# A change to a kernel

A Trainium2 kernel in raw Bass. Each change is traced through the code before it is run; then its result is given, and at the end why.

## The inputs

From the reference program:

~~~python
kernel_name = 'mk_conv_preact_d1_conv_nhwc256_5d8b51'
_drawn_inputs = setup_inputs
def setup_inputs(seed: int = 0):
    np.random.seed(seed)
    _w = jnp.asarray
    def _rec_inputs():
        import jax
        import jax.numpy as jnp
        _gk = jax.random.key(seed)
        x = -0.0003929 + 0.9999 * jax.random.normal(jax.random.fold_in(_gk, 1), (2, 128, 256, 256), jnp.float32)
        return x
    x = _rec_inputs()
    def _L0_conv_setup():
        import jax, jax.numpy as jnp
        import numpy as np
        NUM_HEADS = 4
        key = jax.random.key(seed)
        ks = jax.random.split(key, 5)
        B, T, F, C = (2, 128, 256, 256)
        s = 1.0 / np.sqrt(C)
        return {'x': jax.random.normal(ks[0], (B, T, F, C), jnp.float32), 'w_in': jax.random.normal(ks[1], (3 * C, C), jnp.float32) * s, 'b_in': jax.random.normal(ks[2], (3 * C,), jnp.float32) * 0.01, 'w_out': jax.random.normal(ks[3], (C, C), jnp.float32) * s, 'b_out': jax.random.normal(ks[4], (C,), jnp.float32) * 0.01, 'band': 16}
    _L0_conv_all = _L0_conv_setup()
    _L0_conv_in = {k: v for k, v in _L0_conv_all.items() if k in ('w_in', 'b_in', 'w_out', 'b_out', )}
    del _L0_conv_all
    return {
        "x": x,
        "L0_conv_w_in": _L0_conv_in["w_in"],
        "L0_conv_b_in": _L0_conv_in["b_in"],
        "L0_conv_w_out": _L0_conv_in["w_out"],
        "L0_conv_b_out": _L0_conv_in["b_out"],
    }
def setup_inputs(seed=0):
    import zlib
    import numpy as np
    out = dict(_drawn_inputs(seed))
    spreads = {}
    factors = {'L0_conv_b_in': 4.876, 'L0_conv_b_out': 6.043}
    for name, (base, spread) in spreads.items():
        noise = np.random.default_rng([zlib.crc32(name.encode()), seed]).standard_normal(out[name].shape)
        drawn = base * np.exp(spread * noise) if base else spread * noise
        out[name] = jnp.asarray(drawn.astype(out[name].dtype))
    for name, factor in factors.items():
        out[name] = (out[name] * factor).astype(out[name].dtype)
    return out
~~~

## The kernel

This version passes the check below. Parts that the changes do not touch are left out, as marked.

~~~python
from contextlib import ExitStack
import numpy as np
import concourse.bass as bass
from concourse import mybir
from concourse.alu_op_type import AluOpType as ALU
F32 = mybir.dt.float32
F32R = mybir.dt.float32r
ACT = mybir.ActivationFunctionType
AX_X = mybir.AxisListType.X
P = 128
HEADS = 4
BAND = 16
GROUPS = 32
EPS = 1e-5
MASKED = -1e30
QB = 32
KB = 64
XRING = 4
STAT_RING = 4
CHUNK = 4
# ... lines 21 to 25 left out
def constants(seq):
# ... lines 27 to 33 left out
    size = 2 * P // GROUPS
    average = np.kron(np.eye(P // size, dtype=np.float32), np.full((size, size), 1.0 / size, np.float32))
    spread = np.kron(np.eye(GROUPS, dtype=np.float32), np.ones((1, size), np.float32))
    return mask.reshape(P, -1), unit, average, spread
class Row:
    def __init__(self, fixed, turn=None):
        self.fixed, self.turn = fixed, turn
    def __add__(self, n):
        return Row(self.fixed + n, self.turn)
    def __sub__(self, n):
        return self + -n
    def over(self, n):
        if self.turn is None:
            return self.fixed // n
        return self.turn * (XRING // n) + self.fixed // n
    def slot(self, n):
        return self.fixed % n
    def counts(self, per_row=1):
        return (self.over(1) + 1) * per_row
def banded_attention(nc, x, w_in_t, w_out_t, b_in_c, b_out_r, mask_d, unit_d, average_d, spread_d, out):
    B, R, SEQ, C = x.shape
    D = C // HEADS
    KH = C // P
    TT = SEQ // P
    NB = SEQ // QB
    W3 = 3 * C
    ROWS = B * R
    QSCALE = float(D) ** -0.5
    assert (B, HEADS * QB, KH, TT, D, KB) == (2, P, 2, 2, 64, 2 * QB) and 2 * BAND == QB
    HALO = BAND
# ... lines 64 to 74 stand in the diff
        def sb(name, shape, dt=F32):
            return ctx.enter_context(nc.sbuf_tensor(name, shape, dt))
        def psum(name, shape):
            return ctx.enter_context(nc.psum_tensor(name, shape, F32))
        def sem(name):
            return ctx.enter_context(nc.semaphore(name))
        unit = sb("unit", [P, P])
        average = sb("average", [P, P])
        spread = sb("spread", [GROUPS, C])
        lanes_mean = sb("lanes_mean", [P, P])
        mask = sb("mask", [P, NB * KB])
        b_in = sb("b_in", [P, W3 // P])
        bq = sb("bq", [P, KH])
        b_out = sb("b_out", [P, C])
        w_in = sb("w_in", [P, KH, W3])
        w_out = sb("w_out", [P, KH, C])
        w_scaled = sb("w_scaled", [P, KH, W3])
        w_hi = [sb(f"w_hi{b}", [P, KH, W3], F32R) for b in range(B)]
        w_lo = [sb(f"w_lo{b}", [P, KH, W3], F32R) for b in range(B)]
        wo_hi = sb("wo_hi", [P, KH, C], F32R)
        wo_lo = sb("wo_lo", [P, KH, C], F32R)
        stat_x = sb("stat_x", [P, STAT_RING, CHUNK * TT, C])
# ... lines 97 to 111 stand in the diff
        q_sb = sb("q_sb", [P, KH, NB, 2, QB])
        k_sb = sb("k_sb", [P, KH, SEQ])
        v_even = sb("v_even", [P, 2, TT, C])
        v_odd = sb("v_odd", [P, 2, TT, C])
        score = sb("score", [P, NB, KB])
        peak = sb("peak", [P, NB])
        prob = sb("prob", [P, NB * KB])
        probT = sb("probT", [P, 4, HEADS, 2, QB])
        total = sb("total", [P, NB])
        oT = sb("oT", [P, 2, KH, SEQ + HALO], F32R)
        ps_x = psum("ps_x", [P, KH, SEQ])
        ps_qk = psum("ps_qk", [P, 4, SEQ])
        ps_v = psum("ps_v", [P, TT, C])
        ps_s = psum("ps_s", [P, NB, KB])
        ps_p = psum("ps_p", [P, 4, P])
        ps_o = psum("ps_o", [P, KH, SEQ])
# ... lines 128 to 134 stand in the diff
        stat_taken = sem("stat_taken")
        nat_in = [sem(f"nat_in{i}") for i in range(KH)]
        nat_taken = sem("nat_taken")
# ... lines 138 to 143 stand in the diff
        pool_idle = sem("pool_idle")
        x_in = [sem(f"x_in{i}") for i in range(2)]
        x_turned = sem("x_turned")
        xhi_made = sem("xhi_made")
        xlo_made = sem("xlo_made")
        res_made = sem("res_made")
        qk_done = sem("qk_done")
        qk_kept = sem("qk_kept")
        x_wrapped = sem("x_wrapped")
        v_done = sem("v_done")
        v_kept = sem("v_kept")
        v_moved = [sem(f"v_moved{i}") for i in range(2)]
# ... lines 156 to 158 left out
        s_shifted = sem("s_shifted")
        exp_done = sem("exp_done")
        total_made = sem("total_made")
        total_inverted = sem("total_inverted")
        p_made = sem("p_made")
        p_turned = sem("p_turned")
        p_kept = sem("p_kept")
        o_done = sem("o_done")
        ohi_made = sem("ohi_made")
        olo_made = sem("olo_made")
        halo_made = sem("halo_made")
        y_done = sem("y_done")
# ... lines 171 to 195 stand in the diff
            if row.turn is not None:
                eng.sem_inc(idle, 1)
        def exists(row):
            return row.turn is not None or 0 <= row.fixed < ROWS
        def batch_of(row, b):
            return row.fixed // R if row.turn is None else b
        def later(row):
            return row.turn is not None or row.fixed >= 0
        @block.sync
        def _(sp):
            for dst, src in ((unit, unit_d), (average, average_d), (mask, mask_d), (b_in, b_in_c),
                             (b_out, b_out_r), (spread, spread_d)):
                sp.dma_start(dst[:], src).then_inc(consts_in, 16)
            sp.dma_start(w_in[:], w_in_t.rearrange("(k p) n -> p k n", p=P)).then_inc(consts_in, 16)
            sp.dma_start(w_out[:], w_out_t.rearrange("(k p) n -> p k n", p=P)).then_inc(consts_in, 16)
            def load_stat(place, turn_no, wait):
                if wait is not None:
                    sp.wait_ge(stat_turned, wait)
                sp.dma_start(stat_x[:, place].rearrange("p (r t) c -> p r t c", t=TT),
                             x_rows[:, bass.ds(turn_no * CHUNK, CHUNK)]).then_inc(stat_in[place], 16)
            for n in range(STAT_RING):
                load_stat(n, n, None)
            with sp.Fori(0, R // CHUNK // STAT_RING - 1) as turn:
                for n in range(STAT_RING):
                    load_stat(n, turn * STAT_RING + STAT_RING + n, turn * (4 * STAT_RING) + 4 * (n + 1))
            def load_x(row):
                if row.turn is not None or row.fixed >= XRING:
                    sp.wait_ge(x_turned, (row - XRING + 1).counts())
                    sp.wait_ge(res_made, (row - XRING + 1).counts())
                at = row.slot(XRING)
                sp.dma_start(xr[:, at:at + 2], x_rows[:, bass.ds(row.over(1), 2)]).then_inc(
                    x_in[row.slot(XRING) // 2], 16)
            def load_nat(chunk, k):
                sp.dma_start(nat_x[:, k].rearrange("p (r t) c -> p r t c", t=TT),
                             x_rows[:, bass.ds(chunk * -CHUNK + (ROWS - CHUNK), CHUNK), :, P * k:P * (k + 1)]
                             ).then_inc(nat_in[k], 16)
            def next_nat(quarter):
                if quarter.slot(2) == 1 and (quarter.turn is not None or quarter.fixed + CHUNK < R):
                    sp.wait_ge(nat_taken, quarter.counts())
                    load_nat(quarter.over(CHUNK) + 1, quarter.slot(CHUNK) // 2)
            load_x(Row(0))
            load_x(Row(2))
            for k in range(KH):
# ... lines 239 to 252 stand in the diff
                at = row.slot(XRING)
                sp.dma_start(out_rows[:, bass.ds(row.over(1), 1)], res[:, at:at + 1]).then_inc(y_out[at], 16)
            def move_v(row):
                sp.wait_ge(v_kept, row.counts())
                if later(row - 2):
                    sp.wait_ge(o_done, (row - 2).counts())
                h = row.slot(2)
                sp.dma_start(v_odd[QB:P, h], v_even[0:P - QB, h]).then_inc(v_moved[h], 16)
                sp.dma_start(v_odd[0:QB, h, 0], v_even[P - QB:P, h, TT - 1]).then_inc(v_moved[h], 16)
                sp.dma_start(v_odd[0:QB, h, 1], v_even[P - QB:P, h, 0]).then_inc(v_moved[h], 16)
            move_v(Row(0))
            main(sp, step)
            store(Row(ROWS - 1))
            for at in range(XRING):
                sp.wait_ge(y_out[at], 16 * (ROWS // XRING))
        @block.tensor
        def _(pe):
            def mm(o, l, r, start=True, stop=True):
                return pe.matmul(o, l, r, start=start, stop=stop)
            pe.wait_ge(consts_in, 16 * CONSTS)
            def turn_chunk(n, before):
                for bank in range(4):
                    k, u = bank // 2, bank % 2
                    if before is not None:
                        pe.wait_ge(stat_taken, before - 4 + bank + 1)
                    for j in range(4):
                        last = pe.transpose(stat_banks[bank][:, P * j:P * (j + 1)],
                                            stat_x[:, n, 4 * u + j, P * k:P * (k + 1)], unit[:])
                    last.then_inc(stat_turned, 1)
            for n in range(STAT_RING):
                pe.wait_ge(stat_in[n], 16)
                turn_chunk(n, 4 * n if n else None)
            with pe.Fori(0, R // CHUNK // STAT_RING - 1) as turn:
                for n in range(STAT_RING):
                    pe.wait_ge(stat_in[n], turn * 16 + 32)
# ... lines 288 to 318 stand in the diff
                                            xr[:, row.slot(XRING), t, P * k:P * (k + 1)], unit[:])
                last.then_inc(x_turned, 1)
            def three(o, l_hi, l_lo, r_hi, r_lo, k):
# ... lines 322 to 335 stand in the diff
                turned_product(row, b, range(KH), slice(0, SEQ))
            def turned_product(row, b, parts, tokens):
                h = row.slot(2)
                for m in parts:
                    cols = slice(P * m, P * (m + 1))
                    for k in range(KH):
                        last = three(ps_qk[:, m], w_hi[b][:, k, cols], w_lo[b][:, k, cols],
                                     xT[:, h, 0, k, tokens], xT[:, h, 1, k, tokens], k)
# ... lines 344 to 349 stand in the diff
                    cols = slice(HALO + P * t, HALO + P * (t + 1))
                    for k in range(KH):
                        last = three(ps_v[:, t], xT[:, h, 0, k, cols], xT[:, h, 1, k, cols],
                                     w_hi[b][:, k, 2 * C:], w_lo[b][:, k, 2 * C:], k)
                last.then_inc(v_done, 1)
            def window(ap, start, size):
                if start + size <= SEQ:
                    return ap[:, start:start + size]
                n = SEQ - start
                assert n * 2 == size
                return ap.rearrange("p (a b) -> p a b", b=n)[:, ::-(SEQ // n - 1)]
            def scores(row):
                pe.wait_ge(qk_kept, row.counts(QK_STEPS))
                if later(row - 1):
                    pe.wait_ge(s_masked, (row - 1).counts())
                stand_alone(pe, pe_idle, row)
                for blk, (_, k0, place) in enumerate(BLOCKS):
                    for two in range(KH):
                        last = mm(ps_s[2 * QB * two:2 * QB * (two + 1), blk],
                                  q_sb[:, two, place].rearrange("p a b -> p (a b)"),
                                  window(k_sb[:, two], k0, KB))
                last.then_inc(s_done, 1)
            def turn_p(row):
# ... lines 373 to 378 stand in the diff
            def weigh_v(row):
                half = row.slot(2)
                pe.wait_ge(p_kept, row.counts(2))
                pe.wait_ge(v_moved[half], (row.over(2) + 1) * 48)
                if later(row - 1):
                    pe.wait_ge(olo_made, (row - 1).counts(KH))
                stand_alone(pe, pe_idle, row)
                for i in range(4):
                    v, odd = (v_even, 1) if i < 2 else (v_odd, 0)
                    pair = slice(2 * (i % 2), 2 * (i % 2) + 2)
                    for h in range(HEADS):
                        o = ps_o[D * (h % 2):D * (h % 2 + 1), h // 2].rearrange("p (a u q) -> p a u q", u=2, q=QB)
                        last = mm(o[:, pair, odd], v[:, half, i % 2, D * h:D * (h + 1)], probT[:, i, h])
                last.then_inc(o_done, 1)
            def project_out(row):
                pe.wait_ge(halo_made, row.counts())
                if later(row - 1):
                    pe.wait_ge(y_kept, (row - 1).counts())
                for t in range(TT):
                    cols = slice(HALO + P * t, HALO + P * (t + 1))
                    for k in range(KH):
# ... lines 400 to 424 stand in the diff
            main(pe, step)
            weigh_v(Row(ROWS - 1))
# ... lines 427 to 438 stand in the diff
                act.wait_ge(x_turned, row.counts())
                if later(row - 2):
                    act.wait_ge(v_done, (row - 2).counts())
                for k in range(KH):
                    act.activation(xT[:, row.slot(2), 0, k, HALO:], ps_x[:, k], ACT.Identity,
                                   bias=neg_mean[b][:, k:k + 1]).then_inc(xhi_made, 1)
            def keep_k(row):
                act.wait_ge(qk_done, row.over(1) * 4 + KH)
                if later(row - 1):
                    act.wait_ge(s_done, (row - 1).counts())
                for m in range(KH):
                    act.activation(k_sb[:, m], ps_qk[:, KH + m], ACT.Identity,
                                   bias=b_in[:, KH + m:KH + m + 1]).then_inc(qk_kept, 1)
            def keep_q(row, m):
                act.wait_ge(qk_done, row.counts(4))
                for h in range(2):
                    lanes = slice(D * h, D * (h + 1))
                    act.activation(q_sb[lanes, m, :, h], ps_qk[lanes, m].rearrange("p (a b) -> p a b", b=QB),
                                   ACT.Identity, bias=bq[lanes, m:m + 1], scale=QSCALE).then_inc(qk_kept, 1)
            def keep_v(row):
# ... lines 459 to 463 left out
                act.activation(v_even[:, half], ps_v[:], ACT.Identity).then_inc(v_kept, 1)
            def exponent(row):
# ... lines 466 to 468 left out
                act.activation(prob[:], score[:].rearrange("p a b -> p (a b)"), ACT.Exp).then_inc(exp_done, 1)
            def keep_p(row):
# ... lines 471 to 473 left out
                for c in range(2):
                    lanes = slice(KB * c, KB * (c + 1))
                    act.activation(probT[lanes, :, :, c], ps_p[lanes].rearrange("p i (h q) -> p i h q", q=QB),
                                   ACT.Identity).then_inc(p_kept, 1)
            def o_high(row):
                act.wait_ge(o_done, row.counts())
                if later(row - 1):
                    act.wait_ge(y_done, (row - 1).counts())
                for k in range(KH):
                    act.activation(oT[:, 0, k, 0:SEQ], ps_o[:, k], ACT.Identity,
                                   bias=b_in[:, 2 * KH + k:2 * KH + k + 1]).then_inc(ohi_made, 1)
            act.wait_ge(consts_in, 16 * CONSTS)
            act.wait_ge(zeros_set, 3)
            act.activation(bq[:], b_in[:, 0:KH], ACT.Identity, scale=QSCALE).then_inc(bq_made, 1)
# ... lines 488 to 501 stand in the diff
                if later(t - 1):
                    o_high(t - 1)
                if exists(t + 1):
                    keep_q(t + 1, 0)
                if exists(t + 2):
                    x_high(t + 2, batch_of(t + 2, b))
# ... lines 508 to 521 stand in the diff
            def residual(row):
                pool.wait_ge(x_in[row.slot(XRING) // 2], (row.over(XRING) + 1) * 16)
                at = row.slot(XRING)
                if later(row - XRING):
                    pool.wait_ge(y_out[at], row.over(XRING) * 16)
                pool.tensor_tensor(res[:, at], xr[:, at], b_out[:].unsqueeze(1).broadcast_to([P, TT, C]),
                                   ALU.add).then_inc(res_made, 1)
            def halo(row):
                pool.wait_ge(olo_made, row.counts(KH))
                stand_alone(pool, pool_idle, row)
                pool.tensor_copy(oT[:, :, :, SEQ:SEQ + HALO], oT[:, :, :, 0:HALO]).then_inc(halo_made, 1)
            def wrap_x(row):
                pool.wait_ge(xlo_made, row.counts(KH))
                stand_alone(pool, pool_idle, row)
                h = row.slot(2)
                pool.tensor_copy(xT[:, h, :, :, 0:HALO], xT[:, h, :, :, SEQ:SEQ + HALO]).then_inc(x_wrapped, 1)
# ... lines 538 to 544 stand in the diff
                    halo(t - 1)
                if exists(t + 2):
                    residual(t + 2)
            main(pool, step)
            halo(Row(ROWS - 1))
        @block.vector
# ... lines 551 to 562 stand in the diff
                for j in range(GROUPS // 4):
                    at = (GROUPS // 4 * (n % 2) + j) * GS
                    last = dve.bn_stats(nat_moments[:, GROUPS // 4 * n + j, bass.ds(quarter.over(CHUNK), 1)]
                                        .rearrange("p a s -> p (a s)"), nat_x[:, n // 2, :, at:at + GS])
                last.then_inc(nat_taken, 1)
# ... lines 568 to 628 stand in the diff
                    dve.scalar_tensor_tensor(out=xT[:, row.slot(2), 1, k, HALO:], in0=ps_x[:, k],
                                             scalar=neg_mean[b][:, k:k + 1],
                                             in1=xT[:, row.slot(2), 0, k, HALO:].bitcast(F32),
                                             op0=ALU.add, op1=ALU.subtract).then_inc(xlo_made, 1)
            def mask_scores(row):
                dve.wait_ge(s_done, row.counts())
                if later(row - 1):
                    dve.wait_ge(exp_done, (row - 1).counts())
                dve.tensor_tensor(score[:], ps_s[:], mask[:].rearrange("p (a b) -> p a b", b=KB),
                                  ALU.add).then_inc(s_masked, 1)
            def find_peaks(row):
                dve.wait_ge(s_masked, row.counts())
                dve.tensor_reduce(peak[:], score[:], AX_X, ALU.max).then_inc(peak_found, 1)
            def shift_scores(row):
                dve.wait_ge(peak_found, row.counts())
                dve.tensor_tensor(score[:], score[:], peak[:].unsqueeze(2).broadcast_to([P, NB, KB]),
                                  ALU.subtract).then_inc(s_shifted, 1)
            def o_low(row):
                dve.wait_ge(ohi_made, row.counts(KH))
                for k in range(KH):
                    dve.scalar_tensor_tensor(out=oT[:, 1, k, 0:SEQ], in0=ps_o[:, k],
                                             scalar=b_in[:, 2 * KH + k:2 * KH + k + 1],
                                             in1=oT[:, 0, k, 0:SEQ].bitcast(F32),
                                             op0=ALU.add, op1=ALU.subtract).then_inc(olo_made, 1)
            def keep_y(row):
                dve.wait_ge(y_done, row.counts())
                dve.wait_ge(res_made, row.counts())
                at = row.slot(XRING)
                dve.tensor_tensor(res[:, at], ps_y[:], res[:, at], ALU.add).then_inc(y_kept, 1)
            def sum_exps(row):
                dve.wait_ge(exp_done, row.counts())
                dve.tensor_reduce(total[:], prob[:].rearrange("p (a b) -> p a b", b=KB), AX_X,
                                  ALU.add).then_inc(total_made, 1)
                dve.wait_ge(total_made, row.counts())
                dve.reciprocal(total[:], total[:]).then_inc(total_inverted, 1)
            def divide_exps(row):
                dve.wait_ge(total_inverted, row.counts())
                p = prob[:].rearrange("p (a b) -> p a b", b=KB)
                dve.tensor_tensor(p, p, total[:].unsqueeze(2).broadcast_to([P, NB, KB]),
                                  ALU.mult).then_inc(p_made, 1)
            dve.wait_ge(consts_in, 16 * CONSTS)
# ... lines 670 to 682 stand in the diff
                sum_exps(t)
# ... lines 684 to 699 stand in the diff
def kernel(**inputs):
    import concourse.bacc as bacc
    from concourse.bass_utils import run_bass_kernel_spmd
    x = np.ascontiguousarray(inputs["x"])
    b_in, b_out = np.asarray(inputs["L0_conv_b_in"]), np.asarray(inputs["L0_conv_b_out"])
    mask, unit, average, spread = constants(x.shape[2])
    arrays = {
        "x": x,
        "w_in_t": np.ascontiguousarray(np.asarray(inputs["L0_conv_w_in"]).T),
        "w_out_t": np.ascontiguousarray(np.asarray(inputs["L0_conv_w_out"]).T),
        "b_in_c": np.ascontiguousarray(b_in.reshape(-1, P).T),
        "b_out_r": np.ascontiguousarray(np.broadcast_to(b_out, (P, b_out.size))),
        "mask": mask, "unit": unit, "average": average, "spread": spread,
# ... lines 713 to 720 left out
~~~

## The check

Each version is built for the chip and then run in the instruction-level simulator with its race detector on. The run must end, and the outputs must be finite and agree with the reference within bounds. A version can fail by a data race, a semaphore race, a deadlock, NaN or inf, wrong values, a read of memory that it has not written, or a refusal by the build. The simulator fills memory that was never written with NaN and refuses most reads of bytes that still belong to an earlier tile.

## Change 1, to the kernel above

~~~diff
--- before.py
+++ after.py
@@ -64,11 +64,14 @@
     BLOCKS = block_order(SEQ)
     GS = C // GROUPS
     LEAD = CHUNK
-    LOOP0, LOOP0_END = 2, R - 6
+    EARLY = 2
+    LOOP0, LOOP0_END = EARLY, R - 10
     LOOP1, LOOP1_END = R, ROWS - XRING
-    SUMS = R - LEAD
+    GATHER = R - LEAD - EARLY
+    EIGHTHS = {GATHER - 3: (0,), GATHER - 2: (1,), GATHER - 1: (2,), GATHER: (3, 4), GATHER + 1: (5, 6, 7)}
+    MEET, SPREAD, SCALE = GATHER + 2, GATHER + 3, GATHER + 4
     assert (LOOP0_END - LOOP0) % XRING == 0 and (LOOP1_END - LOOP1) % XRING == 0
-    assert LOOP0_END <= SUMS and CHUNK == XRING == 4 and R % (CHUNK * STAT_RING) == 0
+    assert LOOP0_END <= GATHER - 3 and CHUNK == XRING == 4 and R % (CHUNK * STAT_RING) == 0
     x_rows = x.rearrange("b r (t p) c -> p (b r) t c", p=P)
     out_rows = out.rearrange("b r (t p) c -> p (b r) t c", p=P)
     with ExitStack() as ctx:
@@ -97,15 +100,15 @@
         moments = sb("moments", [P, KH, R // 2, 6])
         nat_x = sb("nat_x", [P, KH, CHUNK * TT, P])
         nat_moments = sb("nat_moments", [P, GROUPS, R // CHUNK, 6])
-        nat_sum = sb("nat_sum", [P, 3, GROUPS])
-        nat_mean = sb("nat_mean", [P, GROUPS])
-        nat_off = sb("nat_off", [P, GROUPS, 2 * R // CHUNK])
+        nat_stat = sb("nat_stat", [P, GROUPS, 2])
+        nat_off = sb("nat_off", [P, GROUPS])
         nat_cols = sb("nat_cols", [GROUPS, 2])
         stat = sb("stat", [P, KH, 2])
         neg_mean = [sb(f"neg_mean{b}", [P, KH]) for b in range(B)]
         rstd = sb("rstd", [P, KH])
         t1 = sb("t1", [P, KH])
         t2 = sb("t2", [P, KH])
+        scrap = sb("scrap", [P, 1])
         xr = sb("xr", [P, XRING, TT, C])
         res = sb("res", [P, XRING, TT, C])
         xT = sb("xT", [P, 2, 2, KH, HALO + SEQ], F32R)
@@ -128,7 +131,7 @@
         ps_y = psum("ps_y", [P, TT, C])
         stat_banks = [ps_x[:].rearrange("p a b -> p (a b)"), ps_v[:].rearrange("p a b -> p (a b)"),
                       ps_qk[:, 0:2].rearrange("p a b -> p (a b)"), ps_qk[:, 2:4].rearrange("p a b -> p (a b)")]
-        ps_x_flat = stat_banks[0]
+        ps_small = ps_p[:].rearrange("p a b -> p (a b)")
         consts_in = sem("consts_in")
         stat_in = [sem(f"stat_in{i}") for i in range(STAT_RING)]
         stat_turned = sem("stat_turned")
@@ -138,6 +141,8 @@
         fin_dve = sem("fin_dve")
         fin_pe = sem("fin_pe")
         fin_act = sem("fin_act")
+        table_back = sem("table_back")
+        w_made = sem("w_made")
         zeros_set = sem("zeros_set")
         bq_made = sem("bq_made")
         pe_idle = sem("pe_idle")
@@ -171,25 +176,30 @@
         y_kept = sem("y_kept")
         y_out = [sem(f"y_out{i}") for i in range(XRING)]
         CONSTS = 8
-        MEANS, VARIANCES, DEVIATIONS, WEIGHTS = (3, 26), (7, 27), (12, 32), (16, 36)
+        MEANS, VARIANCES, DEVIATIONS = (3, 21), (7, 22), (11, 26)
+        W_PARTS = [slice(C, 2 * C), slice(0, C), slice(2 * C, W3)]
         QK_STEPS = 3 * KH
         block = ctx.enter_context(nc.Block())
         def main(eng, step):
-            def quarter(t):
-                return t + LEAD if t.turn is not None or t.fixed < SUMS else None
+            def quarters(t):
+                if t.turn is None and t.fixed < EARLY:
+                    return [t + t.fixed + LEAD, t + t.fixed + LEAD + 1]
+                if t.turn is not None or t.fixed < GATHER:
+                    return [t + EARLY + LEAD]
+                return []
             for t in range(LOOP0):
-                step(Row(t), 0, quarter(Row(t)))
+                step(Row(t), 0, quarters(Row(t)))
             with eng.Fori(0, (LOOP0_END - LOOP0) // XRING) as turn:
                 for k in range(XRING):
                     t = Row(LOOP0 + k, turn)
-                    step(t, 0, quarter(t))
+                    step(t, 0, quarters(t))
             for t in range(LOOP0_END, R):
-                step(Row(t), 0, quarter(Row(t)))
+                step(Row(t), 0, quarters(Row(t)))
             with eng.Fori(0, (LOOP1_END - LOOP1) // XRING) as turn:
                 for k in range(XRING):
-                    step(Row(LOOP1 + k, turn), 1, None)
+                    step(Row(LOOP1 + k, turn), 1, [])
             for t in range(LOOP1_END, ROWS):
-                step(Row(t), 1, None)
+                step(Row(t), 1, [])
         def at_step(t, n):
             return t.turn is None and t.fixed == n
         def stand_alone(eng, idle, row):
@@ -239,14 +249,14 @@
                 load_nat(0, k)
             for n in range(LEAD):
                 next_nat(Row(n))
-            def step(t, b, quarter):
+            def step(t, b, quarters):
                 if t.fixed % 2 == 0 and exists(t + XRING):
                     load_x(t + XRING)
                 if exists(t - 1):
                     store(t - 1)
                 if exists(t + 1):
                     move_v(t + 1)
-                if quarter is not None:
+                for quarter in quarters:
                     next_nat(quarter)
             def store(row):
                 sp.wait_ge(y_kept, row.counts())
@@ -288,31 +298,27 @@
                     turn_chunk(n, turn * (4 * STAT_RING) + 4 * (STAT_RING + n))
             def average_groups():
                 pe.wait_ge(fin_dve, 2)
-                mm(ps_x_flat[:, 0:2 * KH], average[:], stat[:].rearrange("p a b -> p (a b)")).then_inc(fin_pe, 1)
+                mm(ps_small[:, 0:2 * KH], average[:], stat[:].rearrange("p a b -> p (a b)")).then_inc(fin_pe, 1)
                 pe.wait_ge(fin_dve, 5)
-                mm(ps_x_flat[:, 8:8 + KH], average[:], t2[:]).then_inc(fin_pe, 1)
+                mm(ps_small[:, 8:8 + KH], average[:], t2[:]).then_inc(fin_pe, 1)
             def average_lanes(t):
-                if at_step(t, SUMS + 1):
-                    pe.wait_ge(fin_dve, 17)
-                    mm(ps_x_flat[:, 0:GROUPS], lanes_mean[:], nat_sum[:, 0])
-                    mm(ps_x_flat[0:GROUPS, 64:65], nat_sum[:, 0], lanes_mean[:, 0:1]).then_inc(fin_pe, 1)
-                if at_step(t, SUMS + 2):
-                    pe.wait_ge(fin_dve, 24)
-                    mm(ps_x_flat[0:GROUPS, 0:1], nat_sum[:, 1], lanes_mean[:, 0:1]).then_inc(fin_pe, 1)
-                    pe.wait_ge(fin_dve, 25)
+                if at_step(t, MEET):
+                    pe.wait_ge(fin_dve, 15)
+                    mm(ps_small[:, 0:GROUPS], lanes_mean[:], nat_stat[:, :, 0])
+                    mm(ps_small[0:GROUPS, 64:65], nat_stat[:, :, 0], lanes_mean[:, 0:1]).then_inc(fin_pe, 1)
+                if at_step(t, SPREAD):
+                    pe.wait_ge(fin_dve, 19)
+                    mm(ps_small[0:GROUPS, 0:1], nat_off[:], lanes_mean[:, 0:1]).then_inc(fin_pe, 1)
+            def spread_groups(t):
+                if at_step(t, SPREAD):
+                    pe.wait_ge(fin_dve, 20)
                     for k in range(KH):
-                        last = mm(ps_x_flat[:, 8 + 2 * k:10 + 2 * k], spread[:, P * k:P * (k + 1)], nat_cols[:])
+                        last = mm(ps_small[:, 8 + 2 * k:10 + 2 * k], spread[:, P * k:P * (k + 1)], nat_cols[:])
                     last.then_inc(fin_pe, 1)
             def turn_x(row):
                 pe.wait_ge(x_in[row.slot(XRING) // 2], (row.over(XRING) + 1) * 16)
                 if later(row - 1):
                     pe.wait_ge(xlo_made, (row - 1).counts(KH))
-                if at_step(row, 0):
-                    pe.wait_ge(fin_dve, VARIANCES[0])
-                if at_step(row, SUMS + 3):
-                    pe.wait_ge(fin_dve, 20)
-                if at_step(row, R):
-                    pe.wait_ge(fin_dve, VARIANCES[1])
                 for k in range(KH):
                     for t in range(TT):
                         last = pe.transpose(ps_x[:, k, P * t:P * (t + 1)],
@@ -322,14 +328,17 @@
                 mm(o, l_hi, r_hi, start=k == 0, stop=False)
                 mm(o, l_hi, r_lo, start=False, stop=False)
                 return mm(o, l_lo, r_hi, start=False, stop=k == KH - 1)
+            def weights_split(row, b, n):
+                if row.turn is None and row.fixed % R == 0:
+                    pe.wait_ge(fin_dve, DEVIATIONS[b] + n)
             def project_k(row, b):
-                if row.turn is None and row.fixed % R == 0:
-                    pe.wait_ge(fin_dve, WEIGHTS[b])
+                weights_split(row, b, 1)
                 pe.wait_ge(xlo_made, row.counts(KH))
                 if later(row - 1):
                     pe.wait_ge(qk_kept, (row - 1).over(1) * QK_STEPS + KH)
                 turned_product(row, b, (KH, KH + 1), slice(HALO, HALO + SEQ))
             def project_q(row, b):
+                weights_split(row, b, 2)
                 pe.wait_ge(x_wrapped, row.counts())
                 if later(row - 1):
                     pe.wait_ge(qk_kept, (row - 1).counts(QK_STEPS))
@@ -344,6 +353,7 @@
                     last.then_inc(qk_done, 1)
             def project_v(row, b):
                 h = row.slot(2)
+                weights_split(row, b, 3)
                 if later(row - 1):
                     pe.wait_ge(v_kept, (row - 1).counts())
                 for t in range(TT):
@@ -373,6 +383,10 @@
                 pe.wait_ge(p_made, row.counts())
                 if later(row - 1):
                     pe.wait_ge(p_kept, (row - 1).counts(2))
+                if at_step(row, MEET):
+                    pe.wait_ge(fin_dve, 17)
+                if at_step(row, SPREAD):
+                    pe.wait_ge(fin_dve, VARIANCES[1])
                 for i in range(4):
                     last = pe.transpose(ps_p[:, i], prob[:, P * i:P * (i + 1)], unit[:])
                 last.then_inc(p_turned, 1)
@@ -400,25 +414,26 @@
                         last = three(ps_y[:, t], oT[:, 0, k, cols], oT[:, 1, k, cols],
                                      wo_hi[:, k], wo_lo[:, k], k)
                 last.then_inc(y_done, 1)
+            turn_x(Row(0))
             average_groups()
-            turn_x(Row(0))
+            turn_x(Row(1))
             project_k(Row(0), 0)
             project_q(Row(0), 0)
             project_v(Row(0), 0)
-            turn_x(Row(1))
-            def step(t, b, quarter):
+            def step(t, b, quarters):
                 scores(t)
                 if exists(t + 1):
                     project_k(t + 1, batch_of(t + 1, b))
                 if later(t - 1):
                     weigh_v(t - 1)
+                average_lanes(t)
                 if exists(t + 1):
                     project_q(t + 1, batch_of(t + 1, b))
-                average_lanes(t)
                 if exists(t + 2):
                     turn_x(t + 2)
                 if exists(t + 1):
                     project_v(t + 1, batch_of(t + 1, b))
+                spread_groups(t)
                 if later(t - 1):
                     project_out(t - 1)
                 turn_p(t)
@@ -427,12 +442,14 @@
             project_out(Row(ROWS - 1))
         @block.scalar
         def _(act):
-            def split_w(b):
+            def deviations(b):
                 act.wait_ge(fin_dve, VARIANCES[b])
                 act.activation(rstd[:], t1[:], ACT.Sqrt).then_inc(fin_act, 1)
-                for k in range(KH):
-                    act.wait_ge(fin_dve, DEVIATIONS[b] + 1 + k)
-                    act.activation(w_hi[b][:, k], w_scaled[:, k], ACT.Identity).then_inc(fin_act, 1)
+            def bring_table():
+                act.activation(scrap[:], b_in[:, 0:1], ACT.Exp).then_inc(table_back, 1)
+            def split_w(b, n):
+                act.wait_ge(w_made, 3 * b + n + 1)
+                act.activation(w_hi[b][:, :, W_PARTS[n]], w_scaled[:, :, W_PARTS[n]], ACT.Identity).then_inc(fin_act, 1)
             def x_high(row, b):
                 if row.turn is None and row.fixed % R == 0:
                     act.wait_ge(fin_dve, MEANS[b])
@@ -488,14 +505,18 @@
             act.wait_ge(bq_made, 1)
             for k in range(KH):
                 act.activation(wo_hi[:, k], w_out[:, k], ACT.Identity).then_inc(fin_act, 1)
-            split_w(0)
             x_high(Row(0), 0)
+            deviations(0)
+            split_w(0, 0)
+            split_w(0, 1)
+            x_high(Row(1), 0)
+            split_w(0, 2)
+            bring_table()
             keep_k(Row(0))
             for m in range(KH):
                 keep_q(Row(0), m)
             keep_v(Row(0))
-            x_high(Row(1), 0)
-            def step(t, b, quarter):
+            def step(t, b, quarters):
                 if exists(t + 1):
                     keep_k(t + 1)
                 exponent(t)
@@ -508,14 +529,18 @@
                 if exists(t + 1):
                     keep_q(t + 1, 1)
                     keep_v(t + 1)
+                if at_step(t, SCALE):
+                    for n in range(3):
+                        split_w(1, n)
+                if at_step(t, SPREAD):
+                    deviations(1)
+                    bring_table()
                 keep_p(t)
-                if at_step(t, SUMS + 2):
-                    split_w(1)
             main(act, step)
             o_high(Row(ROWS - 1))
         @block.gpsimd
         def _(pool):
-            pool.memset(lanes_mean[:], 1.0 / (P * 2 * R // CHUNK)).then_inc(zeros_set, 1)
+            pool.memset(lanes_mean[:], 1.0 / P).then_inc(zeros_set, 1)
             pool.memset(q_sb[:], 0.0).then_inc(zeros_set, 1)
             pool.memset(probT[:], 0.0).then_inc(zeros_set, 1)
             pool.wait_ge(consts_in, 16 * CONSTS)
@@ -538,7 +563,7 @@
             residual(Row(0))
             wrap_x(Row(0))
             residual(Row(1))
-            def step(t, b, quarter):
+            def step(t, b, quarters):
                 if exists(t + 1):
                     wrap_x(t + 1)
                 if later(t - 1):
@@ -551,12 +576,6 @@
         def _(dve):
             def take_stats(bank, k, pair_no):
                 return dve.bn_stats(moments[:, k, bass.ds(pair_no, 1)].rearrange("p a s -> p (a s)"), bank)
-            with dve.Fori(0, R // CHUNK // STAT_RING) as turn:
-                for n in range(STAT_RING):
-                    for bank in range(4):
-                        k, u = bank // 2, bank % 2
-                        dve.wait_ge(stat_turned, turn * (4 * STAT_RING) + 4 * n + bank + 1)
-                        take_stats(stat_banks[bank], k, turn * (2 * STAT_RING) + 2 * n + u).then_inc(stat_taken, 1)
             def take_quarter(quarter):
                 n = quarter.slot(CHUNK)
                 dve.wait_ge(nat_in[n // 2], (quarter.over(CHUNK) + 1) * 16)
@@ -568,61 +587,62 @@
             def then(count, ins):
                 ins.then_inc(fin_dve, 1)
                 dve.wait_ge(fin_dve, count)
-            def sum_nat(t):
-                seen = nat_moments[:].rearrange("p g c (e s) -> p g (c e) s", e=2)
-                means, squares = seen[:, :, :, 1], seen[:, :, :, 2]
-                if at_step(t, SUMS):
-                    dve.wait_ge(nat_taken, R)
-                    then(17, dve.tensor_reduce(nat_sum[:, 0], means, AX_X, ALU.add))
-                    then(18, dve.tensor_reduce(nat_sum[:, 1], squares, AX_X, ALU.add))
-                if at_step(t, SUMS + 1):
+            def gather(t):
+                if t.turn is None:
+                    for u in EIGHTHS.get(t.fixed, ()):
+                        if u % 2 == 0:
+                            dve.wait_ge(nat_taken, R - 3 + u // 2)
+                        for g in range(GROUPS // 8 * u, GROUPS // 8 * (u + 1)):
+                            last = dve.bn_aggr(nat_stat[:, g], nat_moments[:, g].rearrange("p a s -> p (a s)"))
+                        if u == 7:
+                            last.then_inc(fin_dve, 1)
+            def meet(t):
+                if at_step(t, MEET):
                     dve.wait_ge(fin_pe, 3)
-                    then(19, dve.tensor_copy(nat_mean[:], ps_x_flat[:, 0:GROUPS]))
-                    then(20, dve.tensor_copy(nat_cols[:, 0:1], ps_x_flat[0:GROUPS, 64:65]))
-                if at_step(t, SUMS + 2):
-                    part = CHUNK * TT * GS // 2
-                    then(23, dve.tensor_reduce(nat_sum[:, 2], nat_off[:], AX_X, ALU.add))
-                    then(24, dve.scalar_tensor_tensor(out=nat_sum[:, 1], in0=nat_sum[:, 2], scalar=float(part),
-                                                      in1=nat_sum[:, 1], op0=ALU.mult, op1=ALU.add))
+                    then(16, dve.tensor_copy(nat_cols[:, 0:1], ps_small[0:GROUPS, 64:65]))
+                    then(17, dve.tensor_tensor(nat_off[:], nat_stat[:, :, 0], ps_small[:, 0:GROUPS], ALU.subtract))
+                    then(18, dve.tensor_tensor(nat_off[:], nat_off[:], nat_off[:], ALU.mult))
+                    then(19, dve.tensor_tensor(nat_off[:], nat_off[:], nat_stat[:, :, 1], ALU.add))
+                if at_step(t, SPREAD):
                     dve.wait_ge(fin_pe, 4)
-                    then(25, dve.tensor_copy(nat_cols[:, 1:2], ps_x_flat[0:GROUPS, 0:1]))
+                    then(20, dve.tensor_copy(nat_cols[:, 1:2], ps_small[0:GROUPS, 0:1]))
+            def take_channels(t):
+                if at_step(t, SPREAD):
                     dve.wait_ge(fin_pe, 5)
-                    both = ps_x_flat[:, 8:8 + 2 * KH].rearrange("p (k a) -> p k a", a=2)
-                    then(26, dve.tensor_scalar(neg_mean[1][:], both[:, :, 0], -1.0, None, ALU.mult))
-                    then(27, dve.tensor_scalar(t1[:], both[:, :, 1], 1.0 / part, EPS, ALU.mult, ALU.add))
-            def square_nat(t):
-                if at_step(t, SUMS + 1):
-                    means = nat_moments[:].rearrange("p g c (e s) -> p g (c e) s", e=2)[:, :, :, 1]
-                    then(21, dve.tensor_tensor(nat_off[:], means, nat_mean[:].unsqueeze(2).broadcast_to(
-                        [P, GROUPS, 2 * R // CHUNK]), ALU.subtract))
-                    then(22, dve.tensor_tensor(nat_off[:], nat_off[:], nat_off[:], ALU.mult))
+                    both = ps_small[:, 8:8 + 2 * KH].rearrange("p (k a) -> p k a", a=2)
+                    then(21, dve.tensor_scalar(neg_mean[1][:], both[:, :, 0], -1.0, None, ALU.mult))
+                    then(22, dve.tensor_scalar(t1[:], both[:, :, 1], EPS, None, ALU.add))
             def finish_turned():
                 dve.wait_ge(stat_taken, 4 * (R // CHUNK))
                 for k in range(KH):
                     then(1 + k, dve.bn_aggr(stat[:, k], moments[:, k].rearrange("p a s -> p (a s)")))
                 dve.wait_ge(fin_pe, 1)
-                g = ps_x_flat[:, 0:2 * KH].rearrange("p (a b) -> p a b", b=2)
+                g = ps_small[:, 0:2 * KH].rearrange("p (a b) -> p a b", b=2)
                 then(3, dve.tensor_scalar(neg_mean[0][:], g[:, :, 0], -1.0, None, ALU.mult))
                 then(4, dve.tensor_tensor(t1[:], stat[:, :, 0], neg_mean[0][:], ALU.add))
                 then(5, dve.tensor_tensor(t2[:], t1[:], t1[:], ALU.mult))
                 dve.wait_ge(fin_pe, 2)
                 then(6, dve.tensor_scalar(t1[:], g[:, :, 1], EPS, None, ALU.add))
-                then(7, dve.tensor_tensor(t1[:], ps_x_flat[:, 8:8 + KH], t1[:], ALU.add))
-            def scale_weights(b):
+                then(7, dve.tensor_tensor(t1[:], ps_small[:, 8:8 + KH], t1[:], ALU.add))
+            def invert(b):
                 n = VARIANCES[b]
-                dve.wait_ge(fin_act, KH + (KH + 1) * b + 1)
+                dve.wait_ge(fin_act, KH + 4 * b + 1)
                 then(n + 1, dve.reciprocal(rstd[:], rstd[:]))
-                then(n + 2, dve.tensor_tensor(t2[:], rstd[:], rstd[:], ALU.mult))
+                then(n + 2, dve.scalar_tensor_tensor(out=t2[:], in0=rstd[:], scalar=-0.5, in1=rstd[:],
+                                                     op0=ALU.mult, op1=ALU.mult))
                 then(n + 3, dve.tensor_tensor(t2[:], t2[:], t1[:], ALU.mult))
-                then(n + 4, dve.tensor_scalar(t2[:], t2[:], -0.5, 1.5, ALU.mult, ALU.add))
-                then(n + 5, dve.tensor_tensor(rstd[:], rstd[:], t2[:], ALU.mult))
-                n = DEVIATIONS[b]
+                then(n + 4, dve.scalar_tensor_tensor(out=rstd[:], in0=t2[:], scalar=1.5, in1=rstd[:],
+                                                     op0=ALU.add, op1=ALU.mult))
+            def scale_w(b, n):
                 for k in range(KH):
-                    then(n + 1 + k, dve.tensor_scalar(w_scaled[:, k], w_in[:, k], rstd[:, k:k + 1], None, ALU.mult))
-                for k in range(KH):
-                    dve.wait_ge(fin_act, KH + (KH + 1) * b + k + 2)
-                    then(n + 3 + k, dve.tensor_tensor(w_lo[b][:, k], w_scaled[:, k], w_hi[b][:, k].bitcast(F32),
-                                                      ALU.subtract))
+                    last = dve.tensor_scalar(w_scaled[:, k, W_PARTS[n]], w_in[:, k, W_PARTS[n]],
+                                             rstd[:, k:k + 1], None, ALU.mult)
+                last.then_inc(w_made, 1)
+            def low_w(b, n):
+                dve.wait_ge(fin_act, KH + 4 * b + n + 2)
+                part = W_PARTS[n]
+                dve.tensor_tensor(w_lo[b][:, :, part], w_scaled[:, :, part], w_hi[b][:, :, part].bitcast(F32),
+                                  ALU.subtract).then_inc(fin_dve, 1)
             def x_low(row, b):
                 dve.wait_ge(xhi_made, row.counts(KH))
                 for k in range(KH):
@@ -670,13 +690,25 @@
             for k in range(KH):
                 dve.wait_ge(fin_act, k + 1)
                 dve.tensor_tensor(wo_lo[:, k], w_out[:, k], wo_hi[:, k].bitcast(F32), ALU.subtract)
+            with dve.Fori(0, R // CHUNK // STAT_RING) as turn:
+                for n in range(STAT_RING):
+                    for bank in range(4):
+                        k, u = bank // 2, bank % 2
+                        dve.wait_ge(stat_turned, turn * (4 * STAT_RING) + 4 * n + bank + 1)
+                        take_stats(stat_banks[bank], k, turn * (2 * STAT_RING) + 2 * n + u).then_inc(stat_taken, 1)
             finish_turned()
-            scale_weights(0)
             x_low(Row(0), 0)
+            invert(0)
+            scale_w(0, 0)
+            scale_w(0, 1)
+            low_w(0, 0)
+            scale_w(0, 2)
+            low_w(0, 1)
+            low_w(0, 2)
+            x_low(Row(1), 0)
             for n in range(LEAD):
                 take_quarter(Row(n))
-            x_low(Row(1), 0)
-            def step(t, b, quarter):
+            def step(t, b, quarters):
                 mask_scores(t)
                 find_peaks(t)
                 shift_scores(t)
@@ -684,16 +716,23 @@
                 if later(t - 1):
                     o_low(t - 1)
                 divide_exps(t)
-                sum_nat(t)
+                meet(t)
                 if exists(t + 2):
                     x_low(t + 2, batch_of(t + 2, b))
-                if quarter is not None:
+                take_channels(t)
+                for quarter in quarters:
                     take_quarter(quarter)
+                gather(t)
+                if at_step(t, SCALE):
+                    for n in range(3):
+                        scale_w(1, n)
                 if later(t - 1):
                     keep_y(t - 1)
-                square_nat(t)
-                if at_step(t, SUMS + 2):
-                    scale_weights(1)
+                if at_step(t, SPREAD):
+                    invert(1)
+                if at_step(t, SCALE):
+                    for n in range(3):
+                        low_w(1, n)
             main(dve, step)
             o_low(Row(ROWS - 1))
             keep_y(Row(ROWS - 1))
~~~

### Trace

1. The diff, in order.
 - Constants: EARLY=2, LOOP0_END=R-10, GATHER, EIGHTHS, MEET, SPREAD, SCALE.
 - SBUF: `nat_stat` [P,32,2], `nat_off` [P,32], `scrap` replace `nat_sum`, `nat_mean` and the large `nat_off`.
 - PSUM: small matmuls move from `ps_x_flat` to `ps_small`, a view of `ps_p`.
 - Semaphores: `table_back` and `w_made` are new; `fin_dve`, `fin_pe` and `fin_act` are renumbered.
 - `main`: `quarters(t)` returns a list.
 - Sync: loops over that list.
 - PE: `average_lanes` is renumbered, `spread_groups` and `weights_split` are new, three waits leave `turn_x`, two join `turn_p`, and `turn_x(Row(0))` moves before `average_groups()`.
 - ACT: `split_w` goes by thirds; `deviations` and `bring_table` are new.
 - Pool: `lanes_mean` becomes 1/P.
 - DVE: the stats loop moves after `wo_lo`; gather, meet, take_channels, invert, scale_w and low_w replace the old functions.

2. Trip counts. R=128 and ROWS=256, so LOOP0 runs 2..118, 116 rows, divisible by 4. GATHER=122, MEET=124, SPREAD=125, SCALE=126. Step 0 gives quarters 4 and 5; step 1 gives 6 and 7; step 2 gives 8; step 117 gives 123; step 121 gives 127. With the leading 0..3 that is all 128, once each. At quarter 123 `next_nat` loads chunk 30+1=31, the last; quarter 125 has 125+4≥128 and loads nothing.

3. `fin_dve`: bn_aggr 1 and 2, then 3 to 7, invert 8 to 11, low_w 12 to 14, gather 15, meet 16 to 19, spread 20, channels 21 and 22, invert 23 to 26, low_w 27 to 29. `DEVIATIONS = (11, 26)` plus n=1,2,3 gives 12, 13, 14 for K, Q, V, matching W_PARTS order. `fin_act`: wo_hi 1 and 2, deviations 3, splits 4 to 6, then 7 and 8 to 10; `KH + 4 * b + n + 2` gives 4..6 and 8..10. These agree.

4. Do gathered groups have their last chunk? u=0 covers groups 0..3, last written by quarter 124, and waits `nat_taken` ≥125. u=2 needs quarter 125 and waits 126; u=4 waits 127; u=6 waits 128. Odd u shares its predecessor's quarter. Step 121 has already issued quarter 127, so step 122's wait for 127 can be met.

5. Is the variance right? Each lane gives mean and variance over equal counts; `nat_off` becomes squared offset plus variance, averaged with 1/P. That is the pooled variance, and EPS is added afterwards. In `invert`, t2 = -0.5·r²·t1, then (t2+1.5)·r: the same Newton step as before.

6. Does `ps_small` collide with rows' use of `ps_p`? At MEET, `average_lanes(t)` follows `weigh_v(t - 1)`, whose `pe.wait_ge(p_kept, row.counts(2))` shows ACT has read `ps_p`. Afterwards `turn_p` waits `fin_dve` 17 at MEET and `VARIANCES[1]` = 22 at SPREAD, past DVE's last reads. Row 0's `turn_p` waits `p_made`, far behind count 7. This placement holds.

7. `w_scaled` reuse: scale_w(1) overwrites what ACT's split_w(0) read; DVE passed `fin_act` 6 in low_w(0, 2). `rstd` is overwritten by deviations(1) after `fin_dve` 22, and ACT had already waited on `w_made` for batch 0. Both are ordered.

8. Removed waits in `turn_x`. The old row-0 wait was `pe.wait_ge(fin_dve, VARIANCES[0])`. It served two purposes: the small results lay in `ps_x`, and `ps_x` is also the statistics bank: `stat_banks = [ps_x[:].rearrange("p a b -> p (a b)"), ...`. The first need has gone with `ps_small`. What of the second?

 PE's `turn_chunk` for the last chunk, 31, gets before = 6*16 + 4*(4+3) = 124, so its four banks wait `stat_taken` ≥121, 122, 123, 124. Those values mean only that chunk 30 was read. The reading of chunk 31's bank 0 is increment 125, done by DVE's `take_stats(stat_banks[bank], ...)` after `stat_turned` ≥125.

 After bank 3 of chunk 31 PE's next calls are now `turn_x(Row(0))` and then `average_groups()`. `turn_x(Row(0))` waits `x_in[0]` ≥16; `later(row - 1)` is false for row -1, so there is no `xlo_made` wait. It then transposes into `ps_x[:, k, ...]`, the bytes of bank 0.

9. Could `x_in[0]` carry the missing order? Sync issues `load_x(Row(0))` after its statistics loads, whose final wait is `stat_turned` ≥ 6*16+16 = 112. That is a PE count at chunk 27, and says nothing of DVE reading chunk 31. The load waits on nothing else for row 0. The first PE wait that depends on chunk 31 being read is `fin_dve` ≥2 in `average_groups`, since `finish_turned` waits `stat_taken` ≥128; it now comes after the write. No line closes this.

 In time the overlap is plausible: PE passes the bank-3 wait when DVE has finished chunk 30 (count 124), and DVE must then still read bank 0 of chunk 31, 512 columns, while PE has only four transposes left before `ps_x`. Being late, the PE write could also destroy the statistics. The Trainium skill's PSUM page states that a TensorE write and a VectorE access of one bank and quadrant together raise a collision and are not arbitrated, so nothing in hardware holds the PE back.

10. Remaining places. `turn_x(Row(1))` waits `xlo_made` of row 0, which DVE issues after `finish_turned`, so it is safe. `project_k` and `project_v` write other statistics banks only after `fin_dve` 12 and 14, past every `take_stats`. Startup has no cycle: DVE's `wo_lo` waits `fin_act` 1 and 2, which ACT reaches from constants and memsets; `x_low(Row(0))` needs only `fin_dve` 3 and `x_turned` 1. `take_quarter(0..3)` after `x_low(Row(1))` holds up only sync's `next_nat`, on which row 1's load does not depend. The two `scrap` writes are on ACT with many cross-engine waits between.

11. Weighing. Counts, statistics and the `ps_p` placement hold. The one fault is the unordered pair on `ps_x`: PE's row-0 transposes against DVE's `bn_stats` of chunk 31, bank 0. It lacks an ordering line on every schedule, and comes in the prologue before any output. Wrong statistics would be only its consequence. The forecast is a data race, reported at that PSUM bank.

Verdict before the run: it fails with a data race (chance of passing: 4 in 100).

### Result

The version failed with a data race.

~~~text
PsumBankConflict: PSUM bank conflict (core 0): PE WRITE(ps_x) and the earlier DVE READ(ps_x) both use PSUM bank 0, partitions 0-31, and nothing orders them: the earlier instruction is DVE instruction #127 and engine PE is only synchronized with DVE instructions through #126.
Prior Instruction I-4588 : DVE BNStats out=[dt.float32@moments_set:R[DVE_tmp_4595][[768, 128], [1, 6]]] in=[dt.float32@ps_x_set:[[512, 128], [1, 512]]]  update:S[stat_taken]++1
Current Instruction I-666 :  PE Matmult wait:S[x_in0]>=16 out=[dt.float32@ps_x_set:[[512, 128], [1, 128]]] in=[dt.float32@unit_set:[[128, 128], [1, 128]], dt.float32@xr_set:[[2048, 128], [1, 128]]] start_tensor_calc=True stop_tensor_calc=True is_transpose=True tile_size=(128, 128) tile_position=(0, 0) 
~~~

## Trying a fix

Steps 8 and 9 found this fault. `PE WRITE(ps_x)`, the row-0 transpose that waits only `S[x_in0]>=16`, conflicts with `DVE instruction #127`, a `BNStats` reading the same bank; PE is synchronized only through `#126`. A wait for `stat_taken` 125 must precede that transpose.

~~~diff
--- before.py
+++ after.py
@@ -415,4 +415,5 @@
                                      wo_hi[:, k], wo_lo[:, k], k)
                 last.then_inc(y_done, 1)
+            pe.wait_ge(stat_taken, 4 * (R // CHUNK) - 3)
             turn_x(Row(0))
             average_groups()
~~~

Increment 125 of `stat_taken` belongs to the last chunk's bank 0, the only later reader of `ps_x`; increments 126 to 128 follow it on DVE. The needed transposes are already issued, so no cycle arises. The other statistics banks and `ps_p` stay behind `fin_dve` waits. The remaining risk is a second fault in the handover to batch 1 that this early stop hid; the traced counts speak against one. Chance of passing: 88 in 100.

The patched version passed the check.

The run confirms that the wait cures the race; the patched version was not run on a chip. It adds no more order than `ps_x` needs and keeps the change, giving up only the overlap of the row-0 transposes with that read. The forecast's "the only later reader of `ps_x`" holds only among the statistics reads: `x_high` and `x_low` read it too, after the transposes.

## Why change 1 failed

Before the change `average_groups()` came first: its `fin_dve` 2 is reached only after `stat_taken` 128, and `turn_x` also waited for 7.

The deciding rule, from the Trainium skill's PSUM page, is that two engines must not be in one bank and quadrant unordered. A chip raises an error instead of arbitrating, and an early write could replace data not yet read, so the results could be harmed both when the two overlap and when the write comes first.

The trace in hindsight. Steps 8 and 9 decided it, and they hold in their counts and in the missing order through `x_in[0]`.

Step 10 is false at "holds up only sync's `next_nat`": sync issues in program order, so `move_v(Row(0))` and later loads and stores stand behind those waits too; its finding of no startup cycle stands, since rows 0 to 3 are loaded earlier. Step 1 is false in listing `fin_pe` among the renumbered semaphores: its counts run 1 to 5 in both versions, while `fin_dve` and `fin_act` change. In step 9, "Being late" should be early: only a PE write that comes before DVE's read or overlaps it can destroy the statistics.

The patched version's pass settles, in the simulator, the doubts closed in steps 3 to 7: counts, gathered groups, variance, the `ps_p` placement and the reuse of `w_scaled`. The overlap in time that step 9 called plausible was not measured.

To carry over. When a first write to a reused PSUM bank moves ahead of a call, or loses a wait, list every earlier access to that bank by other engines, reads and writes alike, and check that a wait still orders the write after the last of them on each engine, directly or through another semaphore. For a counted wait, compare the highest count still waited for with the increment of that last access.
